# A change to a kernel

A Trainium2 kernel in raw Bass. Each change is traced through the code before it is run; then its result is given, and at the end why.

## The inputs

From the reference program:

~~~python
kernel_name = 'mk_gnn_resnorm_d2_gnn_r8_408538'
_drawn_inputs = setup_inputs
def setup_inputs(seed: int=0):
    np.random.seed(seed)
    _w = jnp.asarray
    def _rec_inputs():
        import jax
        import jax.numpy as jnp
        _gk = jax.random.key(seed)
        x = -0.000202 + 1 * jax.random.normal(jax.random.fold_in(_gk, 1), (12500, 128), jnp.float32)
        src = jax.random.randint(jax.random.fold_in(_gk, 2), (200000,), 0, 12500, jnp.int32)
        dst = jnp.minimum((12500 * jax.random.uniform(jax.random.fold_in(_gk, 3), (200000,)) ** 2.0).astype(jnp.int32), 99999)
        _o = jnp.argsort(dst, stable=True)
        src = src[_o]
        dst = dst[_o]
        return (x, src, dst)
    x, src, dst = _rec_inputs()
    def _L0_gnn_setup():
        import jax, jax.numpy as jnp
        import numpy as np
        N_NODES = 6250
        N_EDGES = 100000
        D = 128
        L = 3
        key = jax.random.key(seed)
        ks = jax.random.split(key, 8)
        h = jax.random.normal(ks[0], (N_NODES, D), dtype=jnp.float32)
        src = jax.random.randint(ks[1], (N_EDGES,), 0, N_NODES, dtype=jnp.int32)
        dst = jax.random.randint(ks[2], (N_EDGES,), 0, N_NODES, dtype=jnp.int32)
        w_scale = 0.05
        W1 = jax.random.normal(ks[3], (L, D, D), dtype=jnp.float32) * w_scale
        b1 = jnp.zeros((L, D), dtype=jnp.float32)
        W2 = jax.random.normal(ks[4], (L, D, D), dtype=jnp.float32) * w_scale
        b2 = jnp.zeros((L, D), dtype=jnp.float32)
        eps = jnp.zeros((L,), dtype=jnp.float32)
        return {'h': h, 'src': src, 'dst': dst, 'W1': W1, 'b1': b1, 'W2': W2, 'b2': b2, 'eps': eps}
    _L0_gnn_all = _L0_gnn_setup()
    _L0_gnn_in = {k: v for k, v in _L0_gnn_all.items() if k in ('W1', 'b1', 'W2', 'b2', 'eps')}
    del _L0_gnn_all
    def _L1_gnn_setup():
        import jax, jax.numpy as jnp
        import numpy as np
        N_NODES = 2500
        N_EDGES = 80000
        CHANNEL = 128
        LEAKY_ALPHA = 0.2
        key = jax.random.key(seed)
        k_h, k_w, k_a, k_s, k_d = jax.random.split(key, 5)
        C = CHANNEL
        h = jax.random.normal(k_h, (N_NODES, C), dtype=jnp.float32)
        w = jax.random.normal(k_w, (2 * C, C), dtype=jnp.float32) * np.sqrt(2.0 / (3 * C))
        a = jax.random.normal(k_a, (C, 1), dtype=jnp.float32) * np.sqrt(2.0 / (C + 1))
        src = jax.random.randint(k_s, (N_EDGES,), 0, N_NODES, dtype=jnp.int32)
        dst = jax.random.randint(k_d, (N_EDGES,), 0, N_NODES, dtype=jnp.int32)
        return {'h': h, 'w': w, 'a': a, 'src': src, 'dst': dst}
    _L1_gnn_all = _L1_gnn_setup()
    _L1_gnn_in = {k: v for k, v in _L1_gnn_all.items() if k in ('w', 'a')}
    del _L1_gnn_all
    return {'x': x, 'src': src, 'dst': dst, 'L0_gnn_W1': _L0_gnn_in['W1'], 'L0_gnn_b1': _L0_gnn_in['b1'], 'L0_gnn_W2': _L0_gnn_in['W2'], 'L0_gnn_b2': _L0_gnn_in['b2'], 'L0_gnn_eps': _L0_gnn_in['eps'], 'L1_gnn_w': _L1_gnn_in['w'], 'L1_gnn_a': _L1_gnn_in['a']}
def setup_inputs(seed=0):
    import zlib
    import numpy as np
    out = dict(_drawn_inputs(seed))
    spreads = {'L0_gnn_b1': (0.0, 0.1), 'L0_gnn_b2': (0.0, 0.1), 'L0_gnn_eps': (0.0, 2.0)}
    factors = {'L1_gnn_w': 4.339, 'L1_gnn_a': 4.181}
    for name, (base, spread) in spreads.items():
        noise = np.random.default_rng([zlib.crc32(name.encode()), seed]).standard_normal(out[name].shape)
        drawn = base * np.exp(spread * noise) if base else spread * noise
        out[name] = jnp.asarray(drawn.astype(out[name].dtype))
    for name, factor in factors.items():
        out[name] = (out[name] * factor).astype(out[name].dtype)
    return out
~~~

## The kernel

This version passes the check below. Parts that the changes do not touch are left out, as marked.

~~~python
from contextlib import ExitStack
import numpy as np
import concourse.bass as bass
from concourse import mybir
from concourse.alu_op_type import AluOpType as ALU
f32 = mybir.dt.float32
bf16 = mybir.dt.bfloat16
i32 = mybir.dt.int32
i16 = mybir.dt.int16
ACT = mybir.ActivationFunctionType
AX = mybir.AxisListType.X
PE_E, DVE_E, SP_E = mybir.EngineType.PE, mybir.EngineType.DVE, mybir.EngineType.SP
P = 128
D = 128
N = 12500
E = 200000
LAYERS = 3
C = 4
W = C * P
CHUNKS = -(-N // P)
NPAD = CHUNKS * P
BLOCKS = -(-CHUNKS // C)
LAST = BLOCKS - 1
C_LAST = CHUNKS - LAST * C
N_LAST = N - (CHUNKS - 1) * P
WINS = CHUNKS
ROWS = -(-E // P)
TPI = 16
HALF = TPI // 2
T = -(-(ROWS + WINS - 1) // TPI) * TPI
TURNS = T // TPI
GROUPS = T // HALF
RG = -(-T // P)
QROWS = RG * P
QPAD = QROWS * P
QUAD = 4
QUADS = TPI // QUAD
PAIRS = TPI // 2
BANKS = 4
PW = D + 1
ROW = PW + D
NEG_SLOPE = 0.2
LN_EPS = 1e-5
EP = 125
EC = E // EP
PP, PC = 112, 116
HI = CHUNKS
LAYER_A, LAYER_B = LAYERS, LAYERS + 1
LOOKED = (0, 1, 2, 3, 4, 5, 6, 7)
HOT_POOL = (1, 3, 5, 7)
HOT_ACT = (0, 2, 4, 6)
LOOKS = len(LOOKED)
LO_HOTS = 2
AHEAD = 8
LAP = AHEAD * HALF
LAPS = T // LAP
# ... lines 57 to 59 left out
    def __init__(self, eng, sem):
        self.eng, self.sem, self.base, self.k, self.outer = eng, sem, 0, 0, []
    def add(self, ins):
        ins.then_inc(self.sem, 1)
        self.k += 1
    def wait(self):
        self.eng.wait_ge(self.sem, self.base + self.k)
    def enter(self, turn, per_turn):
        self.outer.append((self.base, self.k, per_turn))
        self.base, self.k = self.base + self.k + turn * per_turn, 0
    def leave(self, turns):
        base, k, per_turn = self.outer.pop()
        assert self.k == per_turn, f"a turn adds {self.k}, not {per_turn}"
        self.base, self.k = base, k + turns * per_turn
def gnn(nc, x, src, dst, w1, b1, w2, b2, eps, w, a, out):
    ctx = ExitStack()
    with ctx:
        def sb(name, shape, dt):
            return ctx.enter_context(nc.sbuf_tensor(name, shape, dt))
        def sem(name):
            return ctx.enter_context(nc.semaphore(name))
        def sems(name, n):
            return [sem(f"{name}{i}") for i in range(n)]
        ds = bass.ds
        edge_src = nc.dram_tensor("edge_src", (QROWS, P), i32).ap()
        edge_dst = nc.dram_tensor("edge_dst", (QROWS, P), i32).ap()
        rel_rows = nc.dram_tensor("rel_rows", (QROWS, P), i16).ap()
        lo_rows = nc.dram_tensor("lo_rows", (QROWS, P), i16).ap()
        tile_info = nc.dram_tensor("tile_info", (RG, P), i32).ap()
        table_g = nc.dram_tensor("table_g", (NPAD, D), f32).ap()
        table_p = nc.dram_tensor("table_p", (NPAD, ROW), f32).ap()
        x1_of = nc.dram_tensor("x1_of", (QROWS, P, D), f32).ap()
# ... lines 92 to 94 left out
        def per_tile(at, dt=f32):
            return big[:, at:at + QROWS].bitcast(dt).rearrange("p (r e) -> p r e", r=RG)
        def per_tile16(at):
            return big[:, at:at + QROWS // 2].bitcast(i16).rearrange("p (r e) -> p r e", r=RG)
# ... lines 99 to 114 left out
        iota_i = big[:, pad_at + 2 * PC:pad_at + 2 * PC + P].bitcast(i32)
# ... lines 116 to 144 left out
        hot = sb("hot", [P, HALF, P], f32)
# ... lines 146 to 159 left out
        den_hot = work[:, 8 * W:8 * W + 8 * 2 * P].rearrange("p (s h n) -> p s h n", s=8, h=2)
# ... lines 161 to 168 left out
        iota_f = sb("iota_f", [P, P], f32)
# ... lines 170 to 177 left out
        def piece(n):
            taken[0] += n
            assert taken[0] <= 13 * W + 3 * C * ROW
            return work[:, taken[0] - n:taken[0]]
        ones = piece(P)
        before = piece(P)
# ... lines 184 to 214 left out
        b21 = sb("b21", [P, 2, D], f32)
        b2_last = sb("b2_last", [P, D], f32)
        w_pq = sb("w_pq", [P, 2 * PW], f32)
        a_08 = sb("a_08", [P, PW], f32)
        eps1 = sb("eps1", [P, LAYERS], f32)
        score = sb("score", [P, TPI], f32)
        inside = sb("inside", [P, TPI], f32)
        rel_turn = sb("rel_turn", [P, TPI], f32)
        outside = sb("outside", [P, TPI], f32)
        masked_s = sb("masked_s", [P, TPI], f32)
        exp_now = sb("exp_now", [P, TPI], f32)
        hilo_i = sb("hilo_i", [P, 2, TPI], i32)
        hilo = sb("hilo", [P, 2, TPI], f32)
        psum = ctx.enter_context(nc.psum_tensor("psum", [P, 8, W], f32))
        ps = [psum[:, i, :] for i in range(8)]
        den_ps = ps[4][:, 0:HI]
        const_in = sem("const_in")
        zeroed = sem("zeroed")
        nodes_in = sem("nodes_in")
        weights_in = sem("weights_in")
# ... lines 235 to 273 left out
        hot_ready = sem("hot_ready")
        rows_used = sem("rows_used")
        bank_free = sem("bank_free")
        added = sems("added", HALF)
# ... lines 278 to 299 left out
        pos_ready = sem("pos_ready")
        score_ready = sem("score_ready")
        masked = sem("masked")
        exp_ready = sem("exp_ready")
        exp_kept = sem("exp_kept")
        den_hot_ready = sem("den_hot_ready")
        den_added = sem("den_added")
# ... lines 307 to 309 left out
        lo_hot_ready = sem("lo_hot_ready")
# ... lines 311 to 323 left out
        CONSTS = 10
        WEIGHTS = 10
        DEN_AFTER_PAIR = {3: 0, 4: 1, 5: 2, 6: 3}
        DEN_AFTER_QUAD = {0: (0, 1), 1: (2, 3)}
        USED = TPI
        def stand_alone(eng):
            eng.sem_inc(passed, 1)
        def load_windows(first, engine, n=HALF):
            _, values = nc.values_load_multi_w_load_instructions(
                tile_win[0:1, ds(first, n)], engines=(engine,), min_val=0, max_val=WINS - 1,
                skip_runtime_bounds_check_because="a tile's window, by its making")
            return list(values)
        def n_chunks(b):
            return C_LAST if b == LAST else C
        def agg_chunk(c):
            return agg[:, c * D:(c + 1) * D]
        def agg_block(b):
            return agg[:, b * W:b * W + n_chunks(b) * D]
        def by_chunk(ap, n):
            return ap.rearrange("p (c d) -> p c d", c=n)
        def x_rows(ap, b):
            if b != LAST:
                return [(slice(0, P), slice(0, C), ap[b * W:(b + 1) * W, :].rearrange("(c p) d -> p c d", p=P))]
            n0 = LAST * W
            n1 = n0 + (C_LAST - 1) * P
            return [(slice(0, P), slice(0, C_LAST - 1), ap[n0:n1, :].rearrange("(c p) d -> p c d", p=P)),
                    (slice(0, N_LAST), slice(C_LAST - 1, C_LAST), ap[n1:N, :].rearrange("(c p) d -> p c d", c=1))]
        def table_block(table, b):
            n = n_chunks(b)
            return table[b * W:b * W + n * P, :].rearrange("(c p) f -> p c f", p=P)
        def uses(b, k):
            return b // k
        def x_parts(b):
            return 2 if b == LAST else 1
        def gathers(no, turn):
            return 16 * (no * TURNS + turn + 1)
        def laps(no, lap):
            return 16 * (no * LAPS + lap + 1)
        def flip(eng, bank, rows_in, n):
            for c in range(n):
                ins = eng.transpose(bank[:, c * P:(c + 1) * P], rows_in(c), ident[:, :])
            return ins
# ... lines 366 to 390 left out
            def stage(lane, group):
                sp.dma_start(idx_now[:, lane * HALF:(lane + 1) * HALF], src_t[:, ds(group * HALF, HALF)]).then_inc(staged[lane], 16)
            def stage_first():
                for lane in range(AHEAD):
                    stage(lane, lane)
            def stage_ahead(no):
                with sp.Fori(0, LAPS - 1) as i:
                    for lane in range(AHEAD):
                        sp.wait_ge(rows_used, USED + no * T + i * LAP + (lane + 1) * HALF)
                        stage(lane, (i + 1) * AHEAD + lane)
                for lane in range(AHEAD):
                    sp.wait_ge(rows_used, USED + no * T + (LAPS - 1) * LAP + (lane + 1) * HALF)
                    stage(lane, lane)
            def keep_half(turn, h):
                for q in range(2 * h, 2 * h + 2):
                    for j in range(q * QUAD, (q + 1) * QUAD):
                        sp.wait_ge(row_in[j], gathers(LAYER_A, turn))
                    sp.dma_start(x1_of[ds(turn * TPI + q * QUAD, QUAD), :, :].rearrange("r e d -> e r d"),
                                 slots[:, q * QUAD:(q + 1) * QUAD, PW:ROW]).then_inc(kept[h], 16)
            def release(group_turn, h):
                sp.wait_ge(kept[h], 32 * (group_turn + 1))
                stand_alone(sp)
                sp.wait_ge(rows_used, USED + LAYER_A * T + group_turn * TPI + (h + 1) * HALF)
                sp.sem_inc(free, 1)
# ... lines 415 to 427 left out
            def store_g(stage_no, b):
                s = b % 2
                sp.wait_ge(g_rows_done, stage_no * BLOCKS + b + 1)
                sp.dma_start(table_block(table_g, b), g_rows[:, s, 0:n_chunks(b), :]).then_inc(table_out[s], 16)
            def load_x(b):
                for p, c, rows_of_x in x_rows(x, b):
                    sp.dma_start(x_in[p, b % 3, c, :], rows_of_x).then_inc(x_loaded[b % 3], 16)
# ... lines 435 to 461 left out
            def load_quad(q, turn):
                sp.dma_start(slots[:, q * QUAD:(q + 1) * QUAD, 0:D],
                             x1_of[ds(turn * TPI + q * QUAD, QUAD), :, :].rearrange("r e d -> e r d")).then_inc(x1_in[q], 16)
# ... lines 465 to 507 left out
            def gather_edges(table, to, landed):
                for r in range(RG):
                    pool.indirect_dma_start(out=to[:, r, :], out_offset=None, in_=table,
                                            in_offset=bass.IndirectOffsetOnAxis(ap=row_i[:, r:r + 1], axis=0)) \
                        .then_inc(landed, 16)
# ... lines 513 to 515 left out
            def gather(lane, j, table, wide):
                slot = (lane * HALF + j) % TPI
                at = lane * HALF + j
                pool.indirect_dma_start(out=slots[:, slot, 0:wide], out_offset=None, in_=table,
                                        in_offset=bass.IndirectOffsetOnAxis(ap=idx_now[:, at:at + 1], axis=0)) \
                    .then_inc(row_in[slot], 16)
            def gather_rows(no, table, wide):
                with pool.Fori(0, LAPS) as i:
                    for lane in range(AHEAD):
                        pool.wait_ge(staged[lane], laps(no, i))
                        if no == LAYER_A:
                            pool.wait_ge(free, i * AHEAD + lane + 1)
                            stand_alone(pool)
                        for j in range(HALF):
                            if no != LAYER_A and j % QUAD == 0:
                                pool.wait_ge(rows_used, USED - TPI + no * T + i * LAP + lane * HALF + j + QUAD)
                                stand_alone(pool)
                            gather(lane, j, table, wide)
# ... lines 534 to 554 left out
            def weigh_half(turn, h):
                pool.wait_ge(weight_ready, 2 * turn + h + 1)
                for j in HOT_POOL:
                    t = h * HALF + j
                    pool.wait_ge(rows_used, USED - HALF + LAYER_B * T + turn * TPI + t + 1)
                    stand_alone(pool)
                    pool.tensor_scalar(hot[:, j, :], iota_f[:, :], rel_now[:, t:t + 1], weight[:, t:t + 1],
                                       ALU.is_equal, ALU.mult).then_inc(hot_pool, 1)
# ... lines 563 to 566 left out
        def _(act):
# ... lines 568 to 572 left out
            def row_of(of, l):
                return of[l, :].rearrange("(o d) -> o d", o=1).to_broadcast([P, D])
            act.dma_start(w1_s[:, :], w1[0, :, :]).then_inc(weights_in, 16)
            act.dma_start(w2_s[:, :], w2[LAYERS - 1, :, :]).then_inc(weights_in, 16)
            act.dma_start(b1_s[:, :], b1[0, :].rearrange("(p o) -> p o", o=1)).then_inc(weights_in, 16)
            act.dma_start(b2_last[:, :], row_of(b2, LAYERS - 1)).then_inc(weights_in, 16)
            act.dma_start(w1_next, w1[1:LAYERS, :, :].rearrange("l f d -> f l d")).then_inc(weights_in, 16)
            act.dma_start(w2_first, w2[0:LAYERS - 1, :, :].rearrange("l f d -> f l d")).then_inc(weights_in, 16)
            for l in range(LAYERS - 1):
                act.dma_start(b1_wide[:, l, :], row_of(b1, l + 1)).then_inc(weights_in, 16)
                act.dma_start(b2_col[:, l:l + 1], b2[l, :].rearrange("(p o) -> p o", o=1)).then_inc(weights_in, 16)
            X_PARTS, PART = 4, -(-(CHUNKS - 1) // 4)
# ... lines 585 to 590 left out
            for l in range(LAYERS - 1):
                act.activation(w2_flat[:, l, :], ps[5][:, l * P:(l + 1) * P], ACT.Copy).then_inc(w2_taken, 1)
            act.wait_ge(ones_set, 2)
            act.wait_ge(nodes_in, 16 * (X_PARTS + 1))
            for k in range(X_PARTS):
                c0, c1 = k * PART, CHUNKS if k == X_PARTS - 1 else (k + 1) * PART
                act.activation(agg[:, c0 * D:c1 * D], agg[:, c0 * D:c1 * D], ACT.Copy, scale=eps1[:, 0:1]).then_inc(agg_scaled, 1)
            act.wait_ge(w21_done, LAYERS - 1)
            for l in range(LAYERS - 1):
                act.activation(w21[:, l, :], ps[6][:, l * D:(l + 1) * D], ACT.Copy)
                act.activation(b21[:, l, :], ps[7][:, l * D:(l + 1) * D], ACT.Copy).then_inc(w21_taken, 1)
            def take_z(k):
                act.wait_ge(z_flipped, k + 1)
                if k >= 2:
                    act.wait_ge(up_done, k - 1)
                n = n_chunks(k)
                act.activation(z_t[:, k % 2, 0:n * P], ps[k % 2][:, 0:n * P], ACT.Copy).then_inc(z_taken, 1)
            def relu(stage_no, k, bank, ready, bias):
                act.wait_ge(ready, stage_no * BLOCKS + k + 1)
                if k >= 2:
                    act.wait_ge(down_done, stage_no * BLOCKS + k - 1)
                n = n_chunks(k)
                if bias:
                    ins = act.activation(hid[:, k % 2, 0:n * P], bank[:, 0:n * P], ACT.Relu, bias=b1_s[:, :])
                else:
                    ins = act.activation(hid[:, k % 2, 0:n * P], bank[:, 0:n * P], ACT.Relu)
                ins.then_inc(hid_done, 1)
            def deviation(m, s, n):
                act.wait_ge(var_ready, m + 1)
                act.activation(std[:, s, 0:n], mean_var[:, s, 0:n, 1], ACT.Sqrt, bias=ln_eps[:, :]).then_inc(std_ready, 1)
# ... lines 621 to 627 left out
            for k in range(BLOCKS + 2):
                if k < BLOCKS:
                    relu(2, k, ps[0], z_flipped, False)
                if k >= 2:
# ... lines 632 to 634 left out
                    if b >= 2:
                        act.wait_ge(pq_done, b - 1)
                    act.activation(x1_t[:, b % 2, 0:n * P], ps[2][:, 0:n * P], ACT.Copy).then_inc(x1_taken, 1)
                if k < BLOCKS:
                    deviation(k, k % 3, n_chunks(k))
                if k >= 2:
                    act.wait_ge(pq_done, b + 1)
                    act.activation(p_rows[:, b % 3, 0:n, 0:PW], psum[:, 4:4 + n, 0:PW], ACT.Copy).then_inc(p_taken, 1)
            act.sem_inc(pos_ready, BANKS)
            def load_rel(h, turn):
                act.dma_start(rel_row[:, h, :], rel_rows[ds(turn * TPI + h * HALF, HALF), :]
                              .rearrange("(o g) e -> o (g e)", o=1).to_broadcast([P, HALF * P])).then_inc(rel_in[h], 16)
            def exponentials(i):
                act.wait_ge(masked, i + 1)
                act.activation(exp_now[:, :], masked_s[:, :], ACT.Exp).then_inc(exp_ready, 1)
                act.wait_ge(exp_ready, i + 1)
                act.activation(exp_both[:, 1, ds(i * TPI, TPI)], exp_now[:, :], ACT.Copy, scale=-1.0)
                act.activation(exp_t[:, ds(i * TPI, TPI)], exp_now[:, :], ACT.Copy).then_inc(exp_kept, 1)
            def score_turn(i, last):
                exponentials(i)
                for j in range(PAIRS):
                    if not last and j % (PAIRS // 2) == 1:
                        h = j // (PAIRS // 2)
                        act.wait_ge(hot_t_ready, i * QUADS + 2 * h + 2)
                        load_rel(h, i + 1)
                    if j % 2 == 0:
                        act.wait_ge(score_ready, i * QUADS + j // 2 + 1)
                    act.wait_ge(rows_used, USED + LAYER_A * T + i * TPI + 2 * j + 2)
                    of = by_chunk(ps[j % BANKS][:, 0:2 * PW], 2)
                    act.activation(pos[:, j % BANKS, :, 0:D], of[:, :, 0:D], ACT.Relu)
                    act.activation(pos[:, j % BANKS, :, D:PW], of[:, :, D:PW], ACT.Copy).then_inc(pos_ready, 1)
            act.wait_ge(rel_out, 16)
            for h in range(2):
# ... lines 668 to 673 left out
            act.wait_ge(rows_used, USED + LAYER_B * T)
            def load_lo(s, group):
                act.dma_start(lo_row[:, s, 0:LOOKS * P], lo_rows[ds(group * HALF, LOOKS), :]
                              .rearrange("(o g) e -> o (g e)", o=1).to_broadcast([P, LOOKS * P])).then_inc(lo_in[s], 16)
            def prepare(turn, h, more):
                group = 2 * turn + h
                if more:
                    act.wait_ge(lo_hot_ready, LO_HOTS * (group + 1))
                    load_lo(h, group + 2)
                act.wait_ge(weight_ready, group + 1)
                def distance(n):
                    t = h * HALF + HOT_ACT[n]
                    act.wait_ge(hot_act, len(HOT_ACT) * (group + 2) + max(n - 1, 0))
                    act.activation(away[:, n % 2, :], iota_f[:, :], ACT.Abs, bias=rel_neg[:, t:t + 1]).then_inc(away_ready, 1)
                def weigh(n):
                    j = HOT_ACT[n]
                    t = h * HALF + j
                    act.wait_ge(away_ready, len(HOT_ACT) * group + n + 1)
                    act.wait_ge(rows_used, USED - HALF + LAYER_B * T + turn * TPI + t + 1)
                    act.activation(hot[:, j, :], away[:, n % 2, :], ACT.Relu, bias=weight[:, t:t + 1],
                                   scale=weight_neg[:, t:t + 1]).then_inc(hot_act, 1)
                for n in range(len(HOT_ACT)):
                    distance(n)
                    if n >= 1:
                        weigh(n - 1)
                weigh(len(HOT_ACT) - 1)
            act.sem_inc(hot_act, 2 * len(HOT_ACT))
            act.sem_inc(hot_pool, 2 * len(HOT_POOL))
            for s in range(2):
                load_lo(s, s)
            with act.Fori(0, TURNS - 1) as i:
                for h in range(2):
                    prepare(i, h, True)
            for h in range(2):
                prepare(TURNS - 1, h, False)
            for k in range(BLOCKS + 1):
                if k < BLOCKS:
# ... lines 711 to 722 left out
        def _(pe):
# ... lines 724 to 727 left out
            pe.wait_ge(down_ready, 1)
            pe.matmul(ps[1][:, 0:1], ones[0:EP, :], steps_down[0:EP, :], start=True, stop=True).then_inc(down_summed, 1)
            pe.wait_ge(order_known, 1)
            with pe.If(pe.value_load(unordered[0:1, 0:1], min_val=0, max_val=E) > 0):
                pe.wait_ge(starts_ready, 1)
                pe.matmul(ps[0][0:EP, 0:WINS], ones[0:EP, 0:EP], place[0:EP, :], start=True, stop=True).then_inc(starts_summed, 1)
                with pe.Fori(0, EC) as t:
                    pe.wait_ge(edge_hot_ready, t + 1)
# ... lines 736 to 748 left out
            for l in range(LAYERS - 1):
                pe.wait_ge(w2_taken, l + 1)
                pe.matmul(ps[6][:, l * D:(l + 1) * D], w2_flat[:, l, :], w1_next[:, l, :], start=True, stop=True)
                pe.matmul(ps[7][:, l * D:(l + 1) * D], b2_wide[:, l, :], w1_next[:, l, :], start=True,
                          stop=True).then_inc(w21_done, 1)
            def flip_edges(no, of):
                for q in range(QUADS):
                    m = no * QUADS + q
                    if m >= BANKS:
                        pe.wait_ge(g_taken, m - BANKS + 1)
                    for r in range(4 * q, min(4 * q + 4, RG)):
                        ins = pe.transpose(ps[m % BANKS][:, (r - 4 * q) * P:(r - 4 * q + 1) * P], of[:, r, :], ident[:, :])
                    ins.then_inc(g_flipped, 1)
# ... lines 762 to 765 left out
            pe.wait_ge(g_taken, 2 * QUADS)
            def row_of(t, wide):
                return slots[:, t, 0:wide]
            def sum_tiles(no):
                with pe.Fori(0, TURNS) as i:
                    for t in range(TPI):
                        q = (t % HALF) // QUAD
                        if t % QUAD == 0:
                            pe.wait_ge(added[q * QUAD + QUAD - 1], no * GROUPS + 2 * i + t // HALF + 1)
                            pe.wait_ge(hot_ready, no * 2 * GROUPS + i * QUADS + t // QUAD + 1)
                        pe.wait_ge(row_in[t], gathers(no, i))
                        ins = pe.matmul(ps[t % HALF][:, 0:D], hot[:, t % HALF, :], row_of(t, D), start=True, stop=True)
                        if t % QUAD == QUAD - 1:
                            ins.then_inc(rows_used, QUAD)
                pe.wait_ge(added[HALF - 1], (no + 1) * GROUPS + 1)
            def flip_z(stage_no, k, bank):
                n = n_chunks(k)
                flip(pe, bank, lambda c: agg_chunk(k * C + c), n).then_inc(z_flipped, 1)
            def down(stage_no, k, bank, weight):
                n = n_chunks(k)
                pe.wait_ge(hid_done, stage_no * BLOCKS + k + 1)
                for c in range(n):
                    ins = pe.matmul(bank[:, c * D:(c + 1) * D], hid[:, k % 2, c * P:(c + 1) * P], weight, start=True, stop=True)
                ins.then_inc(down_done, 1)
            sum_tiles(0)
            pe.wait_ge(w21_taken, LAYERS - 1)
            for k in range(BLOCKS + 2):
# ... lines 793 to 796 left out
                if 1 <= k <= BLOCKS:
# ... lines 798 to 801 left out
                    n = n_chunks(b)
                    pe.matmul(ps[2 + b % 2][:, 0:n * P], w1_s[:, :], z_t[:, b % 2, 0:n * P], start=True, stop=True).then_inc(up_done, 1)
                if k >= 2:
                    b = k - 2
# ... lines 806 to 822 left out
            for k in range(BLOCKS + 2):
# ... lines 824 to 827 left out
                if k >= 2:
# ... lines 829 to 831 left out
                    if b >= 1:
                        pe.wait_ge(x1_taken, b)
                    flip(pe, ps[2], lambda c: p_rows[:, b % 3, c, PW:ROW], n).then_inc(x1_flipped, 1)
                if k < BLOCKS:
                    if k >= 2:
# ... lines 837 to 850 left out
            def add_den(i, q):
                pe.wait_ge(den_hot_ready, i * QUADS + q + 1)
                for t in range(q * QUAD, (q + 1) * QUAD):
                    ins = pe.matmul(den_ps, den_hot[:, t % 8, 1, :], den_hot[:, t % 8, 0, 0:HI], start=False, stop=False)
                ins.then_inc(den_added, QUAD)
# ... lines 856 to 874 left out
            for q in range(QUADS):
                add_den(TURNS, q)
            pe.matmul(den_ps, zeros[:, :], zeros[:, 0:HI], start=False, stop=True).then_inc(den_added, 1)
            def look_up(s, group):
                pe.wait_ge(lo_hot_ready, 2 * (group + 1))
                for j in LOOKED:
                    to = ps[4 + 2 * s + j // QUAD][:, (j % QUAD) * HI:(j % QUAD + 1) * HI]
                    for k in range(3):
                        ins = pe.matmul(to, lo_hot[:, s, j * P:(j + 1) * P], rden_3[:, k, :], start=(k == 0), stop=(k == 2))
                ins.then_inc(looked_up, 1)
            def sum_half(turn, h):
                group = 2 * turn + h
                for j in range(HALF):
# ... lines 888 to 896 left out
                    pe.matmul(ps[j // 2][:, (j % 2) * D:(j % 2 + 1) * D], hot[:, j, :], row_of(h * HALF + j, D),
                              start=True, stop=True).then_inc(rows_used, 1)
            pe.wait_ge(rden_ready, 1)
            look_up(0, 0)
# ... lines 901 to 909 left out
        def _(dve):
# ... lines 911 to 923 left out
            dve.memset(ones[:, :], 1.0).then_inc(ones_set, 1)
            dve.wait_ge(consts, CONSTS)
            dve.tensor_copy(iota_f[:, :], iota_i)
            dve.tensor_copy(node_c[:, :], node_i[:, :])
            dve.tensor_copy(tile_c[:, :], tile_i[:, :])
            own.add(dve.tensor_copy(first_f[:, :], first_i[:, :]))
            own.wait()
# ... lines 931 to 979 left out
            dve.memset(a_08[:, D:PW], 1.0)
            dve.tensor_scalar(eps1[:, :], eps1[:, :], 1.0, None, ALU.add).then_inc(ones_set, 1)
            dve.wait_ge(weights_in, 16 * WEIGHTS)
            for l in range(LAYERS - 1):
# ... lines 984 to 1007 left out
            dve.tensor_copy(info_t, ps[4][:, 0:P]).then_inc(info_taken, 1)
            def take_edges(no, to):
                for q in range(QUADS):
                    m = no * QUADS + q
                    wide = min(4 * P, QROWS - 4 * P * q)
                    dve.wait_ge(g_flipped, m + 1)
                    dve.tensor_copy(to[:, 4 * P * q:4 * P * q + wide], ps[m % BANKS][:, 0:wide]).then_inc(g_taken, 1)
            dve.wait_ge(src_in, 16 * RG)
            dve.tensor_copy(g_srcf, g_src).then_inc(g_ready, 1)
# ... lines 1017 to 1028 left out
            def hot_quad(group, q):
                first = group * HALF + q * QUAD
                dve.tensor_tensor(hot[:, q * QUAD:(q + 1) * QUAD, :],
                                  iota_f[:, :].rearrange("p (o n) -> p o n", o=1).to_broadcast([P, QUAD, P]),
                                  rel_t[:, ds(first, QUAD)].rearrange("p (t o) -> p t o", o=1).to_broadcast([P, QUAD, P]),
                                  ALU.is_equal).then_inc(hot_ready, 1)
            def sums_of(window):
                to = agg[:, ds(window * D, D)]
                dve.lower_ap(to)
                return to
            def add_tile(t, window, sums, summed):
                to = sums_of(window)
                if summed:
                    dve.wait_ge(rows_used, USED + LAYER_B * T + t + summed)
                dve.wait_ge(bank_free, HALF + t)
                dve.tensor_tensor(to, to, sums, ALU.add).then_inc(bank_free, 1)
            def add_quad(l, group, q, windows):
                for j in range(q * QUAD, (q + 1) * QUAD):
                    to = sums_of(windows[j])
                    if j % QUAD == 0:
                        dve.wait_ge(rows_used, USED + l * T + group * HALF + (q + 1) * QUAD)
                    if j:
                        dve.wait_ge(added[j - 1], l * GROUPS + group + 2)
                    else:
                        dve.wait_ge(added[HALF - 1], l * GROUPS + group + 1)
                    dve.tensor_tensor(to, to, ps[j][:, 0:D], ALU.add).then_inc(added[j], 1)
            def layer_sums(l):
                dve.wait_ge(rows_used, USED + l * T)
                for q in range(2):
                    hot_quad(0, q)
                def sum_turn(turn, last):
                    windows = load_windows(turn * TPI, DVE_E, TPI)
                    for h in range(2):
                        for q in range(2):
                            add_quad(l, 2 * turn + h, q, windows[h * HALF:(h + 1) * HALF])
                            if not (last and h):
                                hot_quad(2 * turn + h + 1, q)
                with dve.Fori(0, TURNS - 1) as i:
                    sum_turn(i, False)
                sum_turn(TURNS - 1, True)
            def table_rows(stage_no):
                for b in range(BLOCKS):
                    s, n = b % 2, n_chunks(b)
                    dve.wait_ge(down_done, stage_no * BLOCKS + b + 1)
                    before_b = len(range(s, b, 2)) + stage_no * len(range(s, BLOCKS, 2))
                    if before_b:
                        dve.wait_ge(table_out[s], 16 * before_b)
                    dve.tensor_tensor(g_rows[:, s, 0:n, :], by_chunk(ps[4 + s][:, 0:n * D], n),
                                      b21[:, stage_no, :].rearrange("p (o d) -> p o d", o=1).to_broadcast([P, n, D]),
                                      ALU.add).then_inc(g_rows_done, 1)
                    dve.wait_ge(g_rows_done, stage_no * BLOCKS + b + 1)
                    dve.scalar_tensor_tensor(by_chunk(agg_block(b), n), g_rows[:, s, 0:n, :], eps1[:, stage_no + 1:stage_no + 2],
                                             b1_wide[:, stage_no, :].rearrange("p (o d) -> p o d", o=1).to_broadcast([P, n, D]),
                                             ALU.mult, ALU.add).then_inc(agg_set, 1)
                dve.wait_ge(agg_set, (stage_no + 1) * BLOCKS)
            dve.wait_ge(w21_taken, LAYERS - 1)
            layer_sums(0)
            table_rows(0)
            layer_sums(1)
            table_rows(1)
            layer_sums(2)
            def moments(ready, value, of, k, n):
                dve.wait_ge(ready, value)
                for c in range(n):
                    ins = dve.bn_stats(stats[:, k % 2, c, :], of(c))
                own.add(ins)
                own.wait()
                for c in range(n):
                    ins = dve.bn_aggr(mean_var[:, k % 3, c, :], stats[:, k % 2, c, :])
                ins.then_inc(var_ready, 1)
            def inverse(m, s, n):
                dve.wait_ge(var_ready, m + 1)
                dve.wait_ge(std_ready, m + 1)
                own.add(dve.reciprocal(rstd[:, s, 0:n], std[:, s, 0:n]))
                own.wait()
            dve.wait_ge(rel_out, 16)
            dve.wait_ge(lo_out, 16)
            for k in range(BLOCKS + 2):
# ... lines 1107 to 1121 left out
                if k >= 2:
# ... lines 1123 to 1126 left out
                    dve.tensor_copy(q_rows[:, b * C * PW:(b * C + n) * PW].rearrange("p (c f) -> p c f", c=n),
                                    psum[:, 4:4 + n, PW:2 * PW]).then_inc(q_taken, 1)
            def wide(col, n):
                return col.rearrange("p (t o) -> p t o", o=1).to_broadcast([P, QUAD, n])
            def iotas(n):
                return iota_f[:, 0:n].rearrange("p (o n) -> p o n", o=1).to_broadcast([P, QUAD, n])
            def den_quad(i, q):
                here = slice(q * QUAD, (q + 1) * QUAD)
                at = slice((q % 2) * QUAD, (q % 2 + 1) * QUAD)
                dve.wait_ge(den_added, i * TPI + (q + 1) * QUAD)
                own.add(dve.tensor_tensor(den_hot[:, at, 0, 0:HI], iotas(HI), wide(hilo[:, 0, here], HI), ALU.is_equal))
                dve.tensor_tensor(den_hot[:, at, 1, :], iotas(P), wide(hilo[:, 1, here], P), ALU.is_equal)
                own.wait()
                dve.tensor_tensor(den_hot[:, at, 0, 0:HI], den_hot[:, at, 0, 0:HI], wide(exp_now[:, here], HI),
                                  ALU.mult).then_inc(den_hot_ready, 1)
            def scores(i, k):
                dve.wait_ge(pos_ready, BANKS + i * PAIRS + 2 * k + 2)
                at = slice((k % 2) * 2, (k % 2) * 2 + 2)
                of = pos[:, at, :, :].rearrange("p s k d -> p (s k) d")
                own.add(dve.tensor_tensor(of, of, a_08[:, :].rearrange("p (o d) -> p o d", o=1).to_broadcast([P, QUAD, PW]), ALU.mult))
                own.wait()
                dve.tensor_reduce(score[:, k * QUAD:(k + 1) * QUAD], of, axis=AX, op=ALU.add).then_inc(score_ready, 1)
            def mask_scores(i):
                dve.wait_ge(score_ready, 2 + i * QUADS)
                own.add(dve.tensor_tensor(score[:, :], score[:, :], inside[:, :], ALU.mult))
                own.wait()
                dve.tensor_tensor(masked_s[:, :], score[:, :], outside[:, :], ALU.add).then_inc(masked, 1)
            def hot_pairs(i, d):
                if d % 2 == 0:
                    dve.wait_ge(rel_in[d // 2], 16 * (i + 1))
                dve.wait_ge(rows_used, USED + LAYER_A * T + (i - 1) * TPI + QUAD * (d + 1))
                dve.tensor_scalar(hot_t[:, d, :], rel_row[:, d // 2, (d % 2) * QUAD * P:(d % 2 + 1) * QUAD * P],
                                  node_c[:, 0:1], None, ALU.is_equal).then_inc(hot_t_ready, 1)
            def score_turn(i, last):
                mask_scores(i)
                hot_pairs(i, 2)
                hot_pairs(i, 3)
                for k in range(QUADS):
                    scores(i, k)
                    if k == 0:
                        dve.wait_ge(exp_ready, i + 1)
                    for q in DEN_AFTER_QUAD.get(k, ()):
                        den_quad(i, q)
                    if k == QUADS // 2:
                        dve.tensor_single_scalar(hilo_i[:, 0, :], src_t[:, ds(i * TPI, TPI)], 7, ALU.logical_shift_right)
                        own.add(dve.tensor_single_scalar(hilo_i[:, 1, :], src_t[:, ds(i * TPI, TPI)], P - 1, ALU.bitwise_and))
                        own.add(dve.tensor_copy(rel_turn[:, :], rel_t[:, ds(i * TPI, TPI)]))
                        own.wait()
                        dve.tensor_copy(hilo[:, :, :], hilo_i[:, :, :])
                        own.add(dve.tensor_scalar(inside[:, :], rel_turn[:, :], 0.0, None, ALU.is_ge))
                        own.wait()
                        own.add(dve.scalar_tensor_tensor(inside[:, :], rel_turn[:, :], float(P), inside[:, :], ALU.is_lt, ALU.mult))
                        own.wait()
                        own.add(dve.tensor_scalar(outside[:, :], inside[:, :], 1e30, -1e30, ALU.mult, ALU.add))
                    if k >= QUADS // 2 and not last:
                        hot_pairs(i + 1, k - QUADS // 2)
            dve.wait_ge(q_taken, BLOCKS)
            dve.wait_ge(x1_kept, BLOCKS)
            hot_pairs(0, 0)
            hot_pairs(0, 1)
            with dve.Fori(0, TURNS - 1) as i:
                own.enter(i, 14)
# ... lines 1189 to 1191 left out
            mask_scores(TURNS)
            dve.wait_ge(exp_ready, TURNS + 1)
            for q in range(QUADS):
                den_quad(TURNS, q)
# ... lines 1196 to 1213 left out
            own.wait()
            dve.wait_ge(hi_ready, 1)
            dve.wait_ge(exp_kept, TURNS + 1)
            def hot_lo(s, group, lap):
                dve.wait_ge(lo_in[s], 16 * (lap + 1))
                for e0, e1 in ((0, QUAD * P), (QUAD * P, LOOKS * P)):
                    dve.tensor_scalar(lo_hot[:, s, e0:e1], lo_row[:, s, e0:e1], node_c[:, 0:1], None,
                                      ALU.is_equal).then_inc(lo_hot_ready, 1)
            def weights_of(s, group, lap, more):
                here = slice(s * HALF, (s + 1) * HALF)
                dve.wait_ge(hot_act, len(HOT_ACT) * (group + 1))
                dve.wait_ge(hot_pool, len(HOT_POOL) * (group + 1))
                dve.tensor_copy(rel_2[:, :, here], rel_both[:, :, ds(group * HALF, HALF)])
                dve.wait_ge(looked_up, group + 1)
                for j in LOOKED:
                    of = ps[4 + 2 * s + j // QUAD][:, (j % QUAD) * HI:(j % QUAD + 1) * HI]
                    ins = dve.scalar_tensor_tensor(chosen[:, j, :], iota_f[:, 0:HI], hi_t[:, ds(group * HALF + j, 1)], of,
                                                   ALU.is_equal, ALU.mult, accum_out=rden_e[:, s * HALF + j:s * HALF + j + 1])
                own.add(ins)
                given = exp_both[:, :, ds(TPI + group * HALF, HALF)]
                dve.lower_ap(given)
                own.wait()
                dve.tensor_tensor(weight_2[:, :, here], rden_e[:, here].rearrange("p (o t) -> p o t", o=1).to_broadcast([P, 2, HALF]),
                                  given, ALU.mult).then_inc(weight_ready, 1)
            def add_half(turn, h, windows):
                group = 2 * turn + h
                for j in range(HALF):
                    add_tile(group * HALF + j, windows[h * HALF + j], ps[j // 2][:, (j % 2) * D:(j % 2 + 1) * D],
                             0 if j % QUAD else QUAD)
            def turn_windows(turn):
                return load_windows(turn * TPI, DVE_E, TPI)
            hot_lo(0, 0, 0)
            hot_lo(1, 1, 0)
            weights_of(0, 0, 0, True)
            hot_lo(0, 2, 1)
            with dve.Fori(0, TURNS - 2) as i:
                own.enter(i, 2)
                for h in range(2):
                    weights_of(1 - h, 2 * i + h + 1, i + h, True)
                    hot_lo(1 - h, 2 * i + h + 3, i + 1 + h)
                    if h == 0:
                        windows = turn_windows(i)
                    add_half(i, h, windows)
                own.leave(TURNS - 2)
            weights_of(1, GROUPS - 3, TURNS - 2, True)
            hot_lo(1, GROUPS - 1, TURNS - 1)
            windows = turn_windows(TURNS - 2)
            add_half(TURNS - 2, 0, windows)
            weights_of(0, GROUPS - 2, TURNS - 1, False)
            add_half(TURNS - 2, 1, windows)
            weights_of(1, GROUPS - 1, TURNS - 1, False)
            windows = turn_windows(TURNS - 1)
            add_half(TURNS - 1, 0, windows)
            add_half(TURNS - 1, 1, windows)
            dve.wait_ge(bank_free, HALF + T)
            for k in range(BLOCKS + 1):
                if k < BLOCKS:
# ... lines 1271 to 1273 left out
                if k >= 1:
# ... lines 1275 to 1277 left out
                    dve.scalar_tensor_tensor(shift[:, s, 0:n], mean_var[:, s, 0:n, 0], -1.0, rstd[:, s, 0:n],
                                             ALU.mult, ALU.mult).then_inc(shift_ready, 1)
_INS = ["x", "src", "dst", "L0_gnn_W1", "L0_gnn_b1", "L0_gnn_W2", "L0_gnn_b2", "L0_gnn_eps", "L1_gnn_w", "L1_gnn_a"]
def kernel(**inputs):
    import concourse.bacc as bacc
    from concourse.bass_utils import run_bass_kernel_spmd
    nc = bacc.Bacc("TRN2", target_bir_lowering=False, num_devices=1)
    arrays, args = {}, []
    for name in _INS:
        given = np.ascontiguousarray(inputs[name])
        arrays[f"in_{name}"] = given
        args.append(nc.dram_tensor(f"in_{name}", given.shape, mybir.dt.from_np(given.dtype), kind="ExternalInput").ap())
    out = nc.dram_tensor("out", (N, D), f32, kind="ExternalOutput").ap()
    gnn(nc, *args, out)
    return run_bass_kernel_spmd(nc, [arrays], core_ids=[0]).results[0]["out"]
~~~

## The check

Each version is built for the chip and then run in the instruction-level simulator with its race detector on. The run must end, and the outputs must be finite and agree with the reference within bounds. A version can fail by a data race, a semaphore race, a deadlock, NaN or inf, wrong values, a read of memory that it has not written, or a refusal by the build. The simulator fills memory that was never written with NaN and refuses most reads of bytes that still belong to an earlier tile.

## Change 1, to the kernel above

~~~diff
--- before.py
+++ after.py
@@ -215,19 +215,20 @@
         b21 = sb("b21", [P, 2, D], f32)
         b2_last = sb("b2_last", [P, D], f32)
         w_pq = sb("w_pq", [P, 2 * PW], f32)
-        a_08 = sb("a_08", [P, PW], f32)
         eps1 = sb("eps1", [P, LAYERS], f32)
         score = sb("score", [P, TPI], f32)
         inside = sb("inside", [P, TPI], f32)
         rel_turn = sb("rel_turn", [P, TPI], f32)
         outside = sb("outside", [P, TPI], f32)
         masked_s = sb("masked_s", [P, TPI], f32)
-        exp_now = sb("exp_now", [P, TPI], f32)
         hilo_i = sb("hilo_i", [P, 2, TPI], i32)
         hilo = sb("hilo", [P, 2, TPI], f32)
         psum = ctx.enter_context(nc.psum_tensor("psum", [P, 8, W], f32))
         ps = [psum[:, i, :] for i in range(8)]
         den_ps = ps[4][:, 0:HI]
+        iota_ps = ps[7][:, W - P:W]
+        a_08 = ps[6][:, W - PW:W]
+        exp_now = ps[5][:, W - TPI:W]
         const_in = sem("const_in")
         zeroed = sem("zeroed")
         nodes_in = sem("nodes_in")
@@ -677,9 +678,6 @@
                               .rearrange("(o g) e -> o (g e)", o=1).to_broadcast([P, LOOKS * P])).then_inc(lo_in[s], 16)
             def prepare(turn, h, more):
                 group = 2 * turn + h
-                if more:
-                    act.wait_ge(lo_hot_ready, LO_HOTS * (group + 1))
-                    load_lo(h, group + 2)
                 act.wait_ge(weight_ready, group + 1)
                 def distance(n):
                     t = h * HALF + HOT_ACT[n]
@@ -696,14 +694,22 @@
                     distance(n)
                     if n >= 1:
                         weigh(n - 1)
+                    if more and n == 2:
+                        act.wait_ge(lo_hot_ready, LO_HOTS * (group + 3))
+                        load_lo(h, group + 4)
                 weigh(len(HOT_ACT) - 1)
             act.sem_inc(hot_act, 2 * len(HOT_ACT))
             act.sem_inc(hot_pool, 2 * len(HOT_POOL))
             for s in range(2):
                 load_lo(s, s)
-            with act.Fori(0, TURNS - 1) as i:
+            for s in range(2):
+                act.wait_ge(lo_hot_ready, LO_HOTS * (s + 1))
+                load_lo(s, s + 2)
+            with act.Fori(0, TURNS - 2) as i:
                 for h in range(2):
                     prepare(i, h, True)
+            for h in range(2):
+                prepare(TURNS - 2, h, False)
             for h in range(2):
                 prepare(TURNS - 1, h, False)
             for k in range(BLOCKS + 1):
@@ -924,6 +930,7 @@
             dve.memset(ones[:, :], 1.0).then_inc(ones_set, 1)
             dve.wait_ge(consts, CONSTS)
             dve.tensor_copy(iota_f[:, :], iota_i)
+            dve.tensor_copy(iota_ps, iota_i)
             dve.tensor_copy(node_c[:, :], node_i[:, :])
             dve.tensor_copy(tile_c[:, :], tile_i[:, :])
             own.add(dve.tensor_copy(first_f[:, :], first_i[:, :]))
@@ -1029,7 +1036,7 @@
             def hot_quad(group, q):
                 first = group * HALF + q * QUAD
                 dve.tensor_tensor(hot[:, q * QUAD:(q + 1) * QUAD, :],
-                                  iota_f[:, :].rearrange("p (o n) -> p o n", o=1).to_broadcast([P, QUAD, P]),
+                                  iota_ps.rearrange("p (o n) -> p o n", o=1).to_broadcast([P, QUAD, P]),
                                   rel_t[:, ds(first, QUAD)].rearrange("p (t o) -> p t o", o=1).to_broadcast([P, QUAD, P]),
                                   ALU.is_equal).then_inc(hot_ready, 1)
             def sums_of(window):
@@ -1129,7 +1136,7 @@
             def wide(col, n):
                 return col.rearrange("p (t o) -> p t o", o=1).to_broadcast([P, QUAD, n])
             def iotas(n):
-                return iota_f[:, 0:n].rearrange("p (o n) -> p o n", o=1).to_broadcast([P, QUAD, n])
+                return iota_ps[:, 0:n].rearrange("p (o n) -> p o n", o=1).to_broadcast([P, QUAD, n])
             def den_quad(i, q):
                 here = slice(q * QUAD, (q + 1) * QUAD)
                 at = slice((q % 2) * QUAD, (q % 2 + 1) * QUAD)
@@ -1214,11 +1221,16 @@
             own.wait()
             dve.wait_ge(hi_ready, 1)
             dve.wait_ge(exp_kept, TURNS + 1)
-            def hot_lo(s, group, lap):
+            def hot_lo(s, group, lap, added_next=None):
                 dve.wait_ge(lo_in[s], 16 * (lap + 1))
-                for e0, e1 in ((0, QUAD * P), (QUAD * P, LOOKS * P)):
+                windows = []
+                for q in range(LO_HOTS):
+                    e0, e1 = q * QUAD * P, (q + 1) * QUAD * P
                     dve.tensor_scalar(lo_hot[:, s, e0:e1], lo_row[:, s, e0:e1], node_c[:, 0:1], None,
                                       ALU.is_equal).then_inc(lo_hot_ready, 1)
+                    if added_next is not None:
+                        windows += load_windows(added_next * HALF + q * QUAD, DVE_E, QUAD)
+                return windows
             def weights_of(s, group, lap, more):
                 here = slice(s * HALF, (s + 1) * HALF)
                 dve.wait_ge(hot_act, len(HOT_ACT) * (group + 1))
@@ -1238,10 +1250,8 @@
             def add_half(turn, h, windows):
                 group = 2 * turn + h
                 for j in range(HALF):
-                    add_tile(group * HALF + j, windows[h * HALF + j], ps[j // 2][:, (j % 2) * D:(j % 2 + 1) * D],
+                    add_tile(group * HALF + j, windows[j], ps[j // 2][:, (j % 2) * D:(j % 2 + 1) * D],
                              0 if j % QUAD else QUAD)
-            def turn_windows(turn):
-                return load_windows(turn * TPI, DVE_E, TPI)
             hot_lo(0, 0, 0)
             hot_lo(1, 1, 0)
             weights_of(0, 0, 0, True)
@@ -1250,21 +1260,17 @@
                 own.enter(i, 2)
                 for h in range(2):
                     weights_of(1 - h, 2 * i + h + 1, i + h, True)
-                    hot_lo(1 - h, 2 * i + h + 3, i + 1 + h)
-                    if h == 0:
-                        windows = turn_windows(i)
+                    windows = hot_lo(1 - h, 2 * i + h + 3, i + 1 + h, 2 * i + h)
                     add_half(i, h, windows)
                 own.leave(TURNS - 2)
             weights_of(1, GROUPS - 3, TURNS - 2, True)
-            hot_lo(1, GROUPS - 1, TURNS - 1)
-            windows = turn_windows(TURNS - 2)
+            windows = hot_lo(1, GROUPS - 1, TURNS - 1, GROUPS - 4)
             add_half(TURNS - 2, 0, windows)
             weights_of(0, GROUPS - 2, TURNS - 1, False)
-            add_half(TURNS - 2, 1, windows)
+            add_half(TURNS - 2, 1, load_windows((GROUPS - 3) * HALF, DVE_E))
             weights_of(1, GROUPS - 1, TURNS - 1, False)
-            windows = turn_windows(TURNS - 1)
-            add_half(TURNS - 1, 0, windows)
-            add_half(TURNS - 1, 1, windows)
+            for h in range(2):
+                add_half(TURNS - 1, h, load_windows((GROUPS - 2 + h) * HALF, DVE_E))
             dve.wait_ge(bank_free, HALF + T)
             for k in range(BLOCKS + 1):
                 if k < BLOCKS:
~~~

### Trace

1. The diff in order.
   - Allocation: SBUF `a_08` and `exp_now` go. Three PSUM views come: `iota_ps` = bank 7 columns 384..511, `a_08` = bank 6 columns 383..511, `exp_now` = bank 5 columns 496..511.
   - ACT: `load_lo` moves to after `n == 2` in `prepare`, two groups further ahead. A preload of groups 2 and 3 is added, and the loop is one turn shorter. Touched: `lo_row`, `lo_in`, `lo_hot_ready`.
   - DVE: `tensor_copy(iota_ps, iota_i)` is added. `hot_quad` and `iotas` read `iota_ps`.
   - DVE: `hot_lo` loads window registers in two fours, and `add_half` indexes `windows[j]`. The last turns are rewritten.

2. Sizes. `CHUNKS` = 98 = `HI`, and `ROWS` = 1563. 1563 + 97 = 1660 rounds up to `T` = 1664, so `TURNS` = 104 and `GROUPS` = 208. A bank holds 512 fp32.

3. Are the new operands legal? `hot_quad` takes `iota_ps` from PSUM and `rel_t` from SBUF. `den_quad` pairs `iotas` with `hilo`, then `den_hot` with `exp_now`, and `scores` pairs `pos` with `a_08`. Each has one PSUM tensor input, which the Trainium skill's PSUM page permits, and every write is fp32. GpSimd's `weigh_half` still reads `iota_f`. The writer of `a_08[:, 0:D]` is in left-out lines; only `dve.memset(a_08[:, D:PW], 1.0)` is printed.

4. Does another writer touch these bytes while they live?
   - Bank 7: the `w21` product writes 0..255, `sum_tiles` writes 0..127, and the p/q product is read at 0..257. `look_up` for j = 7, s = 1 writes 294..391, which overlaps `iota_ps` at 384..391. The last `iotas` reader is `den_quad(TURNS, q)`. The first `look_up` follows the final `den_ps` matmul and the wait on `rden_ready`. The overlap comes after the last use.
   - Bank 6: `look_up` reaches 391 and crosses `a_08` from 383, but `scores` has ended by then.
   - Bank 5: `table_rows` reads all 512 columns of `ps[5]`, before any `exp_now` is written. The score phase's matmuls into `den_ps` use bank 4, and ACT reads banks 0..3 there.
   No byte is lost in the printed code.

5. `lo_row` prefetch, first trips. ACT loads groups 0 and 1, waits for `lo_hot_ready` 2, loads group 2 into slot 0, waits for 4, and loads group 3 into slot 1. DVE reaches 2 and 4 through `hot_lo(0, 0, 0)` and `hot_lo(1, 1, 0)`, each of which needs only the first loads. `hot_lo(0, 2, 1)` waits for `lo_in[0]` = 32, which load 2 supplies.

6. The same, middle and last. `prepare` of group g waits for 2(g+3), so `hot_lo` of group g+2 must be done. DVE issues it straight after `weights_of` of group g, which needs `hot_act` 4(g+1) = 8 + 4(g-1), covering `prepare` through g-2. At g = 50 the wait is 106 and the load is group 54, while `hot_lo` of group 52 uses the load made by `prepare` of group 48. No cycle forms. The final load comes at i = 101, h = 1: g = 203 loads group 207, the last one. Each `lo_in` gets 1 + 1 + 102 = 104 loads, and `hot_lo(1, 207, 103)` waits for 16·104. The preceding load on a slot has been consumed before the next is issued, so neither the row nor its semaphore is shared in flight.

7. Windows. In the loop `added_next` = 2i + h, and the reads start at (2i+h)·8 and four later, giving eight values for `windows[j]`. The tail uses groups 204, 205, 206 and 207 = `GROUPS - 4` to `GROUPS - 1`. `add_half` handles the same groups. The indices agree.

8. Is `iota_ps` ready for `hot_quad`? The copy is issued before `own.add(dve.tensor_copy(first_f...))` and `own.wait()`, on the same in-order engine, exactly beside the `iota_f` copy. The contents are ready long before `layer_sums(0)`.

9. Which engine is in bank 7 while `hot_quad` reads it? In `sum_tiles`, tile 7 executes `pe.matmul(ps[t % HALF][:, 0:D], ...)`, writing bank 7 columns 0..127 on all partitions. Take layer 0, group 0. DVE issues `hot_quad(0, 0)` and `hot_quad(0, 1)`, bringing `hot_ready` to 2. PE runs tiles 0..3 and raises `rows_used` by 4. At t = 4 it waits for `added[7]` ≥ 1 and `hot_ready` ≥ 2. The second is met; the first asks for group 0's baseline value, the same one that DVE's first `add_quad` awaits. PE may therefore go on through tiles 4, 5, 6 and 7.

10. Meanwhile DVE leaves `dve.wait_ge(rows_used, ... + (q + 1) * QUAD)` at the first four tiles, adds banks 0..3, and issues `hot_quad(1, 0)`, which now reads bank 7. Is it ordered with tile 7 of group 0? `hot_quad` holds no wait. The last `rows_used` wait covered tiles 0..3 only. PE's tile 7 waits on `added[7]` of the previous group and on `hot_ready` 2, both older. Nothing orders the pair in either direction.

11. A middle trip repeats it. For group g, `hot_quad(g+1, 0)` follows `add_quad(g, 0)`, while PE is free to run tiles 4..7 of group g. The previous form read `iota_f` in SBUF and entered only the banks guarded by `added` and `rows_used`. The columns differ (384..511 against 0..127), but the PSUM page says that a different address in the same bank and quadrant still collides, and that guarding is by bank and quadrant. This suspicion stays open as a fault in all three layers.

12. Does bank 5 have the same trouble? `exp_now` is written with `exp_ready`. ACT then waits for `exp_ready` i+1 and runs two Copies reading bank 5. DVE waits for the same value and `den_quad(i, 0)` multiplies by `exp_now`, reading bank 5. In the loop `scores(i, 0)` comes first and waits for a `pos_ready` count that ACT raises only after the Copies; at the tail, `den_quad(TURNS, q)`, neither waits for the other. The same page counts reads against reads as a collision, so the tail holds a second unordered pair, met later. Bank 6 holds `a_08`, which only DVE reads during scoring. The waits left out of `sum_half` do not bear on either finding.

13. Weighing. Prefetch counts, window indices, operand legality and byte lifetimes close. What remains is bank sharing: DVE on `iota_ps` against PE's tile 7, reached from the first group of layer 0, then ACT against DVE on `exp_now`. The bytes are disjoint or only read, so a byte-level check would see nothing and the values would be right. The forecast is a PSUM bank conflict, with a pass as the alternative if only overlapping bytes count.

Verdict before the run: it fails with a data race (chance of passing: 36 in 100).

### Result

The version failed with a data race.

~~~text
PsumBankConflict: PSUM bank conflict (core 0): DVE READ(psum) and the earlier PE WRITE(psum) both use PSUM bank 7, partitions 0-31, and nothing orders them: the earlier instruction is PE instruction #55 and engine DVE is only synchronized with PE instructions through #51.
Prior Instruction I-3783 :  PE Matmult out=[dt.float32@psum_set+3584:[[4096, 128], [1, 128]]] in=[dt.float32@rows_set+1799:[[4112, 128], [1, 128]], dt.float32@hot_set+896:[[1024, 128], [1, 128]]] start_tensor_calc=True stop_tensor_calc=True tile_size=(128, 128) tile_position=(0, 0)  update:S[rows_used]+=4
Current Instruction I-6154 : DVE TensorTensor out=[dt.float32@hot_set:[[1024, 128], [1, 512]]] in=[dt.float32@psum_set+3968:[[4096, 128], [0, 4], [1, 128]], dt.float32@rel_both_set:R[DVE_tmp_6159][[3328, 128], [1, 4], [0, 128]]] op=AluOpType.is_equal  update:S[hot_ready]++1
~~~

## Trying a fix

Steps 9 and 10 found this: PE's write at `psum_set+3584` is tile 7; DVE's `hot_quad` reads `+3968`, synchronized only through PE #51, not #55. All eight banks hold sums there, so `hot_quad` needs SBUF's `iota_f`. Step 12's `exp_now` pair, at the tail, is ordered by `exp_kept`, which is put at both printed waits.

~~~diff
--- before.py
+++ after.py
@@ -1037,5 +1037,5 @@
                 first = group * HALF + q * QUAD
                 dve.tensor_tensor(hot[:, q * QUAD:(q + 1) * QUAD, :],
-                                  iota_ps.rearrange("p (o n) -> p o n", o=1).to_broadcast([P, QUAD, P]),
+                                  iota_f[:, :].rearrange("p (o n) -> p o n", o=1).to_broadcast([P, QUAD, P]),
                                   rel_t[:, ds(first, QUAD)].rearrange("p (t o) -> p t o", o=1).to_broadcast([P, QUAD, P]),
                                   ALU.is_equal).then_inc(hot_ready, 1)
@@ -1172,5 +1172,5 @@
                     scores(i, k)
                     if k == 0:
-                        dve.wait_ge(exp_ready, i + 1)
+                        dve.wait_ge(exp_kept, i + 1)
                     for q in DEN_AFTER_QUAD.get(k, ()):
                         den_quad(i, q)
@@ -1198,5 +1198,5 @@
             score_turn(TURNS - 1, True)
             mask_scores(TURNS)
-            dve.wait_ge(exp_ready, TURNS + 1)
+            dve.wait_ge(exp_kept, TURNS + 1)
             for q in range(QUADS):
                 den_quad(TURNS, q)
~~~

`hot_quad` leaves bank 7, so no DVE read there meets `sum_tiles`. `exp_kept` follows both ACT Copies, which need nothing further from DVE, so no cycle arises; the last wait also orders them before `look_up` reuses bank 5. SBUF use is unchanged. The risk left is a left-out line that writes the upper columns of bank 6 or 7 before scoring, or another bank pair hidden so far. A pass is likelier. Chance of passing: 80 in 100.

The patched version passed the check.

The pass confirms that taking `hot_quad` off bank 7 removes the reported pair; the patched version was not run on a chip. The `exp_kept` waits, not tested alone, order step 12's reads but give up, at the tail, the overlap of `den_quad` with ACT's Copies. "no DVE read there meets `sum_tiles`" is too wide: `add_quad` still reads `ps[7]`, ordered after PE's write by `rows_used` and before the next one by `added`. "needs SBUF's `iota_f`" is too strong: four 128-column sums fit one 512-column bank.

## Why change 1 failed

The rule is that of the Trainium skill's PSUM page: accesses by two engines to one bank and quadrant must be ordered, disjoint columns and reads against reads included. Before the change `hot_quad` read `iota_f` in SBUF, and DVE entered the banks of the sums under `rows_used` and `added`.

A run on a chip could go wrong too: the page reports `PSUM_COLLISION` and wrong data for colliding readers.

The trace in hindsight. The forecast was right. Steps 9 and 10 decided it, and step 11 applied the bank rule to disjoint columns. Step 4 misnames one product: columns 0..255 of `ps[7]` hold what ACT copies into `b21`, while the product for `w21` is in `ps[6]`. The column range it gives is right, and the slip changes nothing in the forecast.

The second pair, in step 12, holds by the code only at the tail, for `den_quad(TURNS, q)`. The failing run stopped before it, and the patched version mended it unseen, so no run shows whether the check would have reported it.

The patched run went through to the end, which bears out the prefetch counts of steps 5 and 6 and the window indices of step 7. The writer of `a_08[:, 0:D]` in step 3 lies in left-out lines; the pass shows only that the values it left were good enough for the bounds.

To carry over. When a constant moves from SBUF into unused columns of a PSUM bank, list every other engine's access to that bank in the same partition quadrants, whatever the columns, that may run while the constant is written or read, and find the wait that orders each pair, reads against reads included.
